# A change to a kernel

A Trainium2 kernel in raw Bass. Each change is traced through the code before it is run; then its result is given, and at the end why.

## The inputs

From the reference program:

~~~python
kernel_name = 'mk_vit_tower_d1_tok_img768_r4_b8002a'
~~~

The reference program's inputs, by name, type and shape:

~~~text
x: float32 [32, 3, 96, 96]
L0_tok_ln1_g: float32 [768]
L0_tok_ln1_b: float32 [768]
L0_tok_W: float32 [768, 192]
L0_tok_b: float32 [192]
L0_tok_ln2_g: float32 [192]
L0_tok_ln2_b: float32 [192]
L0_tok_cls_token: float32 [192]
L0_tok_pos_embed: float32 [1, 37, 192]
L0_attn_W_lin: float32 [576, 192]
L0_attn_b_lin: float32 [576]
L0_attn_conv_w: float32 [576, 1, 3]
L0_attn_conv_b: float32 [576]
L0_attn_W_out: float32 [192, 192]
L0_attn_b_out: float32 [192]
L0_attn_h_param: float32 [2, 192, 512]
L0_attn_win_b: float32 [1, 192, 1]
L0_attn_alphas: float32 [1, 192, 1]
L0_attn_Bmat: float32 [2, 1, 192, 1]
L0_ffn_input_ids: int32 [1, 512]
L0_ffn_gate_w: float32 [192, 8]
L0_ffn_gate_bias: float32 [8]
L0_ffn_w1: float32 [8, 192, 768]
L0_ffn_w2: float32 [8, 768, 192]
L0_ffn_w3: float32 [8, 192, 768]
L0_ffn_w1s: float32 [192, 768]
L0_ffn_w2s: float32 [768, 192]
L0_ffn_w3s: float32 [192, 768]
~~~

## The kernel

This version passes the check below. Parts that the changes do not touch are left out, as marked.

~~~python
from contextlib import ExitStack
import concourse.bass as bass
from concourse import mybir
ALU = mybir.AluOpType
ACT = mybir.ActivationFunctionType
F32 = mybir.dt.float32
F16 = mybir.dt.float16
I32 = mybir.dt.int32
AX = mybir.AxisListType
P = 128
B = 32
HB = 2
BH = B // HB
L = 37
LT = P // BH
TH = -(-L // LT)
LP = TH * LT
TILES = HB * TH
COLS = LP * BH
REAL = L * BH
PD = 768
FC = PD // P
D = 192
DT = D - P
ORDER = 2
PE_LAGS = (6, 9)
CB = REAL // 2
E = 8
I = 768
IC = I // P
EPS = 1e-5
LIMIT = 10.0
SILU_LIMIT = 9.999546021312975
SPLIT = COLS // 2
TOPK = 2
NX = E + 1
HI = I // 2
ROUTED = (TOPK * B * L + E * (P - 1)) // P
NT = TILES + ROUTED
GROUP = 4
GROUPS = (ROUTED - 2) // GROUP
assert TILES % 2 == 0 and ROUTED == GROUP * GROUPS + 2
ROW = 4 * P
SLOT = 6 * I + 2 * IC * D
W2_AT = 6 * I
CHUNKS = 3
CHUNK = 2 * I
RING = 3
KEPT = 5
C_BLIN, C_TAP, C_CONVB, C_ALPHA, C_WINB, C_BMAT = 0, 3, 12, 15, 16, 17
NCH = C_BMAT + ORDER
T_REAL, T_DOWN = 0, TILES
T_FULL, T_TILE = T_DOWN + TILES * E, T_DOWN + TILES * E + TILES
NTAB = T_TILE + (2 * B * L + E * (P - 1)) // P
def build(nc, xtok, xfeat, pos, ident, steps, w_in, g1, b1, rows, cls, wlin_m, wlin_t, chan_m, chan_t,
          hp_m, hp_t, wout_m, wout_t, gate_m, gate_t, gate_b, tables, upper, w1, w3, w2, out):
    with ExitStack() as ctx:
        def sb(name, shape, dt=F32):
            return ctx.enter_context(nc.sbuf_tensor(name, shape, dt))
        def sem(name):
            return ctx.enter_context(nc.semaphore(name))
        ps = ctx.enter_context(nc.psum_tensor("ps", [P, 8, 512], F32))
        ps_tok = ps[:, 0:6, :].rearrange("p (a b) (h n) -> p a (b h) n", a=HB, h=2)
        ps_flat = ps[:, :, :].rearrange("p b n -> p (b n)")
        def psum16(bank, n):
            return ps[:, bank, 0:n // 2].bitcast(F16)
        def cut(tensor, dt=F32):
            at = [0]
            def take(*shape, dtype=F32):
                n = 1
                for k in shape:
                    n *= k
                words = n // 2 if dtype == F16 else n
                view = tensor[:, at[0]:at[0] + words]
                at[0] += words
                assert at[0] <= tensor.shape[1], (at[0], tensor.shape)
                if dtype == F16:
                    view = view.bitcast(F16)
                if len(shape) == 1:
                    return view
                names = "abcd"[:len(shape)]
                return view.rearrange(f"p ({' '.join(names)}) -> p {' '.join(names)}", **dict(zip(names, shape)))
            return take
        id_sb = sb("id_sb", [P, P])
        id16 = sb("id16", [P, P], F16)
        ones = sb("ones", [P, P])
        zeros = sb("zeros", [P, ROW], F16)
        g1_sb = sb("g1_sb", [P, FC])
        b1_sb = sb("b1_sb", [P, FC])
        rows_sb = sb("rows_sb", [P, 4, D])
        cls_sb = sb("cls_sb", [BH, D])
        chan = [sb("chan_m_sb", [P, NCH]), sb("chan_t_sb", [P, NCH])]
        hp = [sb("hp_m_sb", [P, ORDER, L]), sb("hp_t_sb", [P, ORDER, L])]
        habs = [sb("habs_m", [P, ORDER, L]), sb("habs_t", [P, ORDER, L])]
        win = [sb("win_m", [P, L]), sb("win_t", [P, L])]
        hrec = sb("hrec", [P, ORDER, L])
        h0 = [sb("h0_m", [P, ORDER]), sb("h0_t", [P, ORDER])]
        step_sb = sb("step_sb", [P, L])
        gate = [sb("gate_m_sb", [P, E]), sb("gate_t_sb", [P, E])]
# ... lines 100 to 110 left out
        gr = sb("gr", [P, 4, TILES])
        tab = sb("tab", [P, NTAB])
        upper_sb = sb("upper_sb", [P, P])
        run = sb("run", [P, TILES + 1, E])
        tiles_of = sb("tiles_of", [P, E])
        first_tile = sb("first_tile", [P, E + 1])
        counts = sb("counts", [P, 2, TILES * E])
        scratch = sb("scratch", [P, ROUTED * E])
        wk = sb("wk", [P, TOPK, TILES])
        slot_f = sb("slot_f", [P, TOPK, TILES])
        slot_i = sb("slot_i", [P, TOPK, TILES], I32)
        place_f = sb("place_f", [1, ROUTED])
        place_i = sb("place_i", [1, ROUTED], I32)
        slots = sb("slots", [P, NX * SLOT // 2])
        w16 = slots[:, :].bitcast(F16)
        stage = sb("stage", [P, RING, CHUNK])
        LATE = 3
        take = cut(slots[:, (NX - LATE) * SLOT // 2:])
        u = [take(HB, COLS), take(1, COLS)]
        v = [take(HB, COLS), take(1, COLS)]
        z = [take(HB, COLS), take(1, COLS)]
        x = [[take(HB, COLS), take(1, COLS)] for _ in range(ORDER)]
        y = z
        x_at = (NX - LATE) * SLOT // 2 + 9 * COLS
        x_tok = [slots[:, x_at + 3 * COLS * i:x_at + 3 * COLS * (i + 1)].rearrange("p (t n) -> p t n", t=TILES) for i in range(ORDER)]
        u_flat = u_tok[:, :, :].rearrange("p t n -> p (t n)")
        soft = [[u_flat[:, 0:HB * COLS].rearrange("p (h n) -> p h n", h=HB),
                 u_flat[:, HB * COLS:].rearrange("p (h n) -> p h n", h=1)], x[0]]
        take = cut(slots[:, (NX - LATE) * SLOT // 2 + 3 * COLS:])
        xt = take(KEPT, PD)
        xf = take(KEPT, FC, P)
        gathered = slots[:, 0:TILES * TOPK * D].rearrange("p (t k n) -> p t k n", t=TILES, k=TOPK)
        front = sb("front", [P, 8832])
        take = cut(front)
        w_sb = take(FC, D)
        wg_sb = take(FC, D)
        b1_wide = take(FC, P)
        pos_sb = take(TH, D)
        colsum = take(D)
        shift = take(D)
        wlin = [take(3 * D), take(3 * D)]
        wout = [take(D), take(D)]
        diag = [take(2, PE_LAGS[0], P)]
        diag.append(cut(front)(2, PE_LAGS[1], P))
        take = cut(front)
        xr = take(TILES, ROW, dtype=F16)
        xs = take(2, ROW, dtype=F16)
        xT = take(2, 4, P, dtype=F16)
        sg = take(2, HI)
        uc = take(2, HI)
        hid = take(2, HI)
        hhl = take(2, 2, HI, dtype=F16)
        hT = take(2, 2, 2 * HI, dtype=F16)
        ybuf = take(2, D)
        x_rows = nc.dram_tensor("x_rows", [ROUTED * P, ROW], F16).ap()
        y_rows = nc.dram_tensor("y_rows", [ROUTED * P, D], F32).ap()
        names = """s_small s_front s_out ones_set dve_c act_c pool_c wg_ready win_exp hw_ready habs_ready hsum_ready
            cols_ready emb_ready emb_read var_ready std_ready utok_ready uT_ready u_ready zps_ready z_copied
            tap2_ready taps_done xT_ready exp_done rec_ready soft_ready sT_ready s_copied v_ready
            wout_ready o_ready gate_ps gexp gln gsq g1s g2s g3s pos_ready nmx_ready
            zero_set zero_out stats_done xhi_ready xlo_ready m_ready pre_ready pre_copied slots_ready place_ready s_scatter
            hi_split lo_split x_turned x_copied up_done silu_done clip_done h_ready hi_done lo_done h_turned ha_copied
            hb_copied down_done y_copied summed id16_set diag_ready v_base conv_ready s_turned h0_ready""".split()
        S = {n: sem(n) for n in names}
        (s_small, s_front, s_out, ones_set, dve_c, act_c, pool_c, wg_ready, win_exp, hw_ready, habs_ready, hsum_ready,
         cols_ready, emb_ready, emb_read, var_ready, std_ready, utok_ready, uT_ready, u_ready, zps_ready, z_copied,
         tap2_ready, taps_done, xT_ready, exp_done, rec_ready, soft_ready, sT_ready, s_copied, v_ready,
         wout_ready, o_ready, gate_ps, gexp, gln, gsq, g1s, g2s, g3s, pos_ready, nmx_ready,
         zero_set, zero_out, stats_done, xhi_ready, xlo_ready, m_ready, pre_ready, pre_copied, slots_ready, place_ready, s_scatter,
         hi_split, lo_split, x_turned, x_copied, up_done, silu_done, clip_done, h_ready, hi_done, lo_done, h_turned, ha_copied,
         hb_copied, down_done, y_copied, summed, id16_set, diag_ready, v_base, conv_ready, s_turned, h0_ready) = S.values()
        s_x = [sem(f"s_x{j}") for j in range(KEPT)]
        s_w = [sem(f"s_w{r}") for r in range(RING)]
        s_xs = [sem(f"s_xs{j}") for j in range(2)]
        s_y = [sem(f"s_y{j}") for j in range(2)]
        s_gather = [sem(f"s_gather{t}") for t in range(TILES)]
        block = ctx.enter_context(nc.Block())
        small = [(w_sb, w_in), (id_sb[:, :], ident), (g1_sb[:, :], g1), (b1_sb[:, :], b1), (rows_sb[:, :, :], rows),
                 (chan[0][:, :], chan_m), (chan[1][:, :], chan_t), (hp[0][:, :, :], hp_m), (hp[1][:, :, :], hp_t),
                 (step_sb[:, :], steps)]
        later = [(pos_sb, pos), (cls_sb[:, :], cls), (wlin[0], wlin_m), (wlin[1], wlin_t),
                 (wout[0], wout_m), (wout[1], wout_t), (gate[0][:, :], gate_m),
                 (gate[1][:, :], gate_t), (gateb_sb[:, :], gate_b), (tab[:, :], tables), (upper_sb[:, :], upper)]
        NSMALL = 16 * len(small)
        NFRONT = 16 * len(later)
        N_DMAS = (3, 3, 1)
        EARLY = (NX - LATE) * CHUNKS
        def half(hb):
            return slice(64 * hb, 64 * hb + 64)
        def weights(e, q):
            at = e * SLOT + (q * 3 * I if q < 2 else W2_AT)
            n = 3 if q < 2 else 2
            w = I if q < 2 else IC * D
            return w16[:, at:at + n * w].rearrange("p (a n) -> p a n", a=n)
        def loaded(eng, c):
            eng.wait_ge(s_w[c % RING], 16 * sum(N_DMAS[k % 3] for k in range(c + 1) if k % RING == c % RING))
        def at_least(eng, s, value):
            if not isinstance(value, int) or value > 0:
                eng.wait_ge(s, value)
        def load_chunk(eng, c):
            e, q = divmod(c, CHUNKS)
            r = c % RING
            if c >= RING:
                eng.wait_ge(lo_split, c - RING + 1)
            src = (w1, w3)[q] if q < 2 else w2
            if q < 2:
                eng.dma_start(stage[:, r, 0:I], src[e, 0:P, :]).then_inc(s_w[r], 16)
                for hb in range(HB):
                    eng.dma_start(stage[half(hb), r, I:2 * I], src[e, P:D, :]).then_inc(s_w[r], 16)
            else:
                eng.dma_start(stage[:, r, 0:IC * D].rearrange("p (c n) -> p c n", c=IC),
                             src[e].rearrange("(c p) n -> p c n", p=P)).then_inc(s_w[r], 16)
        @block.sync
        def _(sp):
            for dst, src in small:
                sp.dma_start(dst, src).then_inc(s_small, 16)
            def patches(t):
                k = t % KEPT
                if t >= KEPT:
                    sp.wait_ge(stats_done, t - KEPT + 1)
                    sp.wait_ge(emb_ready, t - KEPT + 1)
                sp.dma_start(xt[:, k, :], xtok[t]).then_inc(s_x[k], 16)
                sp.dma_start(xf[:, k, :, :], xfeat[t]).then_inc(s_x[k], 16)
            for t in range(KEPT):
                patches(t)
            for dst, src in later:
                sp.dma_start(dst, src).then_inc(s_front, 16)
            for c in range(RING):
                load_chunk(sp, c)
            for t in range(KEPT, TILES):
                patches(t)
            for c in range(RING, NX * CHUNKS):
                load_chunk(sp, c)
                if c == RING:
                    sp.wait_ge(zero_set, 1)
                    sp.dma_start(x_rows.rearrange("(s p) n -> p s n", p=P),
                                 zeros[:, :].rearrange("p (a n) -> p a n", a=1).to_broadcast([P, ROUTED, ROW])).then_inc(zero_out, 16)
            sp.wait_ge(s_scatter, 16 * TILES * TOPK)
            def load_x(s, par):
                sp.dma_start(xs[:, par, :], x_rows[bass.ts(s - TILES, P), :]).then_inc(s_xs[par], 16)
            def store_y(s, par):
                sp.wait_ge(y_copied, s + 1)
                sp.dma_start(y_rows[bass.ts(s - TILES, P), :], ybuf[:, par, :]).then_inc(s_y[par], 16)
            def tiles(s0, n, first=False, last=False):
                for i in range(n):
                    s = s0 + i
                    if not last:
                        sp.wait_ge(x_turned, s + 1)
                        load_x(s + 2, i % 2)
                    if not (first and i == 0):
                        store_y(s - 1, 1 - i % 2)
            load_x(TILES, 0)
            load_x(TILES + 1, 1)
            tiles(TILES, GROUP, first=True)
            with sp.Fori(1, GROUPS) as q:
                tiles(q * GROUP + TILES, GROUP)
            tiles(NT - 2, 2, last=True)
            store_y(NT - 1, 1)
            for hb in range(HB):
                for j in range(TH):
                    n = min(LT, L - j * LT)
                    sp.wait_ge(summed, hb * TH + j + 1)
                    sp.dma_start(out[hb * BH:(hb + 1) * BH, j * LT:j * LT + n, :].rearrange("b l e -> l b e"),
                                 h_tok[0:n * BH, hb * TH + j, :]).then_inc(s_out, 16)
            sp.wait_ge(s_out, 16 * TILES)
            sp.wait_ge(s_y[0], 8 * ROUTED)
            sp.wait_ge(s_y[1], 8 * ROUTED)
        @block.gpsimd
        def _(pool):
            chain = [0]
            def link(ins):
                chain[0] += 1
                ins.then_inc(pool_c, 1)
                pool.wait_ge(pool_c, chain[0])
            pool.memset(ones[:, :], 1.0).then_inc(ones_set, 1)
            pool.memset(zeros[:, :], 0.0).then_inc(zero_set, 1)
            pool.wait_ge(s_front, NFRONT)
            pool.tensor_copy(id16[:, :], id_sb[:, :]).then_inc(id16_set, 1)
            pool.wait_ge(id16_set, 1)
            link(pool.tensor_tensor(cls_sb[:, :], cls_sb[:, :], pos_sb[0:BH, 0, :], ALU.add))
            pool.tensor_tensor(pos_sb[:, :, :], pos_sb[:, :, :],
                               rows_sb[:, 2:3, :].to_broadcast([P, TH, D]), ALU.add).then_inc(pos_ready, 1)
            pool.wait_ge(pos_ready, 1)
            pool.tensor_tensor(wout[0][:, 0:P], wout[0][:, 0:P], id_sb[:, :], ALU.add).then_inc(wout_ready, 1)
            pool.wait_ge(wout_ready, 1)
            pool.tensor_tensor(wout[1][0:64, P:D], wout[1][0:64, P:D], id_sb[0:64, 0:64], ALU.add).then_inc(wout_ready, 1)
            pool.wait_ge(wout_ready, 2)
            pool.tensor_tensor(wout[1][64:P, P:D], wout[1][64:P, P:D], id_sb[64:P, 64:P], ALU.add).then_inc(wout_ready, 1)
            pool.wait_ge(wout_ready, 3)
            def split_low(c):
                e, q = divmod(c, CHUNKS)
                r = c % RING
                w = weights(e, q)
                n = I if q < 2 else IC * D
                loaded(pool, c)
                pool.wait_ge(hi_split, c + 1)
                if q < 2:
                    link(pool.tensor_tensor(w[64:P, 2, :], stage[64:P, r, I:2 * I], w[64:P, 2, :], ALU.subtract))
                pool.tensor_tensor(w[:, 1, :], stage[:, r, 0:n], w[:, 0, :], ALU.subtract).then_inc(lo_split, 1)
                pool.wait_ge(lo_split, c + 1)
            for c in range(NX * CHUNKS):
                split_low(c)
            pool.wait_ge(xlo_ready, 2 * HB)
            pool.wait_ge(slots_ready, 1)
            pool.wait_ge(zero_out, 16)
            for t in range(TILES):
                n = min(LT, L - (t % TH) * LT) * BH
                for k in range(TOPK):
                    pool.indirect_dma_start(x_rows, bass.IndirectOffsetOnAxis(slot_i[0:n, k, t:t + 1], 0),
                                            xr[0:n, t, :], None).then_inc(s_scatter, 16)
            pool.wait_ge(s_y[0], 8 * ROUTED)
            pool.wait_ge(s_y[1], 8 * ROUTED)
            for t in range(TILES):
                n = min(LT, L - (t % TH) * LT) * BH
                for k in range(TOPK):
                    pool.indirect_dma_start(gathered[0:n, t, k, :], None, y_rows,
                                            bass.IndirectOffsetOnAxis(slot_i[0:n, k, t:t + 1], 0)).then_inc(s_gather[t], 16)
        @block.scalar
        def _(act):
            chain = [0]
            def link(ins):
                chain[0] += 1
                ins.then_inc(act_c, 1)
                act.wait_ge(act_c, chain[0])
            act.wait_ge(s_small, NSMALL)
            for k in range(2):
                act.activation(win[k][:, :], step_sb[:, :], ACT.Exp, scale=chan[k][:, C_ALPHA:C_ALPHA + 1]).then_inc(win_exp, 1)
            done = [0]
            def split_high(n):
                for c in range(done[0], done[0] + n):
                    e, q = divmod(c, CHUNKS)
                    r = c % RING
                    loaded(act, c)
                    w = weights(e, q)
                    if q < 2:
                        act.activation(w[:, 0:3:2, :], stage[:, r, :].rearrange("p (a n) -> p a n", a=2), ACT.Copy).then_inc(hi_split, 1)
                    else:
                        act.activation(w[:, 0, :], stage[:, r, 0:IC * D], ACT.Copy).then_inc(hi_split, 1)
                done[0] += n
            act.wait_ge(hw_ready, 2)
            for k in range(2):
                act.activation(habs[k][:, :, :], hp[k][:, :, :], ACT.Abs).then_inc(habs_ready, 1)
            def sqrt(n):
                for hb in range(HB):
                    act.wait_ge(var_ready, 2 * n + hb + 1)
                    act.activation(std[:, hb * TH:(hb + 1) * TH], std[:, hb * TH:(hb + 1) * TH], ACT.Sqrt).then_inc(std_ready, 1)
            def diagonals(i):
                act.wait_ge(h0_ready, 2)
                for m in range(2):
                    for j in range(PE_LAGS[i]):
                        tap = hp[m][:, i, j:j + 1] if j else h0[m][:, i:i + 1]
                        act.activation(diag[i][:, m, j, :], id_sb[:, :], ACT.Copy, scale=tap).then_inc(diag_ready, 1)
# ... lines 363 to 370 left out
            def copy_uT(n, m, t):
                for hb in range(HB):
                    act.wait_ge(uT_ready, 2 * n + hb + 1)
                    act.activation(m[:, hb, :], ps_flat[:, hb * 2048:hb * 2048 + COLS], ACT.Copy).then_inc(u_ready, 1)
                    act.activation(t[half(hb), 0, :], ps_flat[half(hb), hb * 2048 + 1024:hb * 2048 + 1024 + COLS], ACT.Copy).then_inc(u_ready, 1)
# ... lines 376 to 392 left out
            def exps(i):
                act.wait_ge(nmx_ready, i + 1)
                for t in range(TILES):
                    act.activation(x_tok[i][:, t, :], ps_tok[:, t // TH, t % TH, 0:D], ACT.Exp, bias=mx[:, i, t:t + 1],
                                   accum_out=sums[:, i, t:t + 1]).then_inc(exp_done, 1)
            def scale_rows(i):
                act.wait_ge(rec_ready, i + 1)
                for t in range(TILES):
                    act.activation(x_tok[i][:, t, :], x_tok[i][:, t, :], ACT.Copy, scale=sums[:, i, t:t + 1]).then_inc(soft_ready, 1)
            def copy_back(i):
                for r in range(4):
                    act.wait_ge(s_turned, 4 * i + r + 1)
                    to = soft[i][0][:, r, :] if r < 2 else soft[i][1][half(r - 2), 0, :]
                    src = ps_flat[:, 3072:3072 + COLS] if r < 2 else ps_flat[half(r - 2), 3072:3072 + COLS]
                    act.activation(to, src, ACT.Copy).then_inc(s_copied, 1)
# ... lines 408 to 418 left out
            for hb in range(HB):
                ts = slice(hb * TH, (hb + 1) * TH)
                act.wait_ge(utok_ready, TILES + (hb + 1) * TH)
                act.activation(xr[:, ts, 0:P], u_tok[:, ts, 0:P], ACT.Copy).then_inc(xhi_ready, 1)
                for r in range(2):
                    ins = act.activation(xr[:, ts, P + r * DT:P + (r + 1) * DT], u_tok[:, ts, P:D], ACT.Copy)
                    if r:
                        ins.then_inc(xhi_ready, 1)
            copy_uT(1, u[0], u[1])
            act.wait_ge(g1s, 1)
# ... lines 429 to 435 left out
            def silu(s, hh):
                k = 2 * s + hh
                act.wait_ge(up_done, k + 1)
                at_least(act, h_ready, k - 1)
                act.activation(sg[:, hh, :], ps[:, hh, 0:HI], ACT.Silu).then_inc(silu_done, 1)
            def high(s, hh):
                k = 2 * s + hh
                act.wait_ge(h_ready, k + 1)
                at_least(act, h_turned, k - 1)
                act.activation(hhl[:, hh, 0, :], hid[:, hh, :], ACT.Copy).then_inc(hi_done, 1)
            def copy_x(s, par):
                act.wait_ge(x_turned, s + 1)
                at_least(act, up_done, 2 * s - 2)
                act.activation(xT[:, par, :, :].rearrange("p a n -> p (a n)"), psum16(6, ROW), ACT.Copy).then_inc(x_copied, 1)
            def copy_hb(s, par):
                act.wait_ge(h_turned, 2 * s + 2)
                at_least(act, down_done, s - 1)
                act.activation(hT[:, par, 1, :], psum16(5, 2 * HI), ACT.Copy).then_inc(hb_copied, 1)
            def tiles(s0, n, last=False):
                for i in range(n):
                    s, par = s0 + i, i % 2
                    silu(s, 0)
                    copy_hb(s - 1, 1 - par)
                    high(s, 0)
                    silu(s, 1)
                    if not (last and i == n - 1):
                        copy_x(s + 1, 1 - par)
                    high(s, 1)
# ... lines 464 to 481 left out
        def _(dve):
            chain = [0]
            def link(ins):
                chain[0] += 1
                ins.then_inc(dve_c, 1)
                dve.wait_ge(dve_c, chain[0])
            vr = [0]
            def norm_stats(src, hb, width, n):
                t0 = hb * TH
                for t in range(t0, t0 + TH):
# ... lines 492 to 498 left out
                    if n == 0:
                        ins.then_inc(stats_done, 1)
                        dve.wait_ge(stats_done, t + 1)
                    else:
                        link(ins)
                dve.tensor_scalar(std[:, t0:t0 + TH], mv[:, t0:t0 + TH, 1], EPS, None, ALU.add).then_inc(var_ready, 1)
            def norm_scale(hb, n):
                t0 = hb * TH
                dve.wait_ge(std_ready, 2 * n + hb + 1)
                link(dve.reciprocal(rstd[:, t0:t0 + TH], std[:, t0:t0 + TH]))
            dve.wait_ge(s_small, NSMALL)
            dve.wait_ge(ones_set, 1)
            for c in range(FC):
                dve.tensor_scalar(wg_sb[:, c, :], w_sb[:, c, :], g1_sb[:, c:c + 1], None, ALU.mult).then_inc(wg_ready, 1)
                dve.tensor_scalar(b1_wide[:, c, :], ones[:, :], b1_sb[:, c:c + 1], None, ALU.mult).then_inc(wg_ready, 1)
            dve.wait_ge(win_exp, 2)
            for k in range(2):
# ... lines 516 to 528 left out
            for hb in range(HB):
# ... lines 530 to 534 left out
                for t in range(t0, t0 + TH):
                    dve.tensor_scalar(u_tok[:, t, :], ps_tok[:, t // TH, t % TH, 0:D], rstd[:, t:t + 1], None, ALU.mult).then_inc(emb_read, 1)
                dve.wait_ge(emb_read, t0 + TH)
                for t in range(t0, t0 + TH):
# ... lines 539 to 561 left out
            def row_max(i):
                dve.wait_ge(xT_ready, i + 1)
                link(dve.tensor_reduce(mx[:, i, :].rearrange("p (h t) -> p h t", h=HB), ps_tok[:, :, 0:TH, 0:D], AX.X, ALU.max))
                dve.tensor_scalar(mx[:, i, :], mx[:, i, :], -1.0, None, ALU.mult).then_inc(nmx_ready, 1)
            def row_scale(i):
                dve.wait_ge(exp_done, TILES * (i + 1))
                dve.reciprocal(sums[:, i, :], sums[:, i, :]).then_inc(rec_ready, 1)
# ... lines 569 to 623 left out
            for hb in range(HB):
                ts = slice(hb * TH, (hb + 1) * TH)
                dve.wait_ge(xhi_ready, 2 * (hb + 1))
                dve.tensor_tensor(xr[:, ts, 2 * P:3 * P], u_tok[:, ts, 0:P], xr[:, ts, 0:P], ALU.subtract).then_inc(xlo_ready, 1)
                for r in range(2):
                    ins = dve.tensor_tensor(xr[:, ts, 3 * P + r * DT:3 * P + (r + 1) * DT], u_tok[:, ts, P:D],
                                            xr[:, ts, P:P + DT], ALU.subtract)
                    if r:
                        ins.then_inc(xlo_ready, 1)
            dve.wait_ge(gate_ps, 1)
            G = gs
# ... lines 635 to 637 left out
            dve.wait_ge(gexp, 1)
            dve.tensor_scalar(G[:, 2, :], G[:, 1, :], 1.0, None, ALU.add).then_inc(g2s, 1)
            dve.wait_ge(g2s, 1)
            link(dve.tensor_scalar(G[:, 8, :], G[:, 2, :], 1.0, None, ALU.subtract))
# ... lines 642 to 649 left out
            def v3(k):
                return G[:, k, :].rearrange("p (t e) -> p t e", e=E)
            def over(k):
                return gr[:, k, :].rearrange("p (t a) -> p t a", a=1).to_broadcast([P, TILES, E])
# ... lines 654 to 664 left out
            def chosen():
                real = tab[:, T_REAL:T_REAL + TILES].rearrange("p (t a) -> p t a", a=1).to_broadcast([P, TILES, E])
                for k in range(TOPK):
                    link(dve.tensor_tensor(v3(10 + k), v3(10 + k), real, ALU.mult))
                dve.tensor_tensor(G[:, 12, :], G[:, 10, :], G[:, 11, :], ALU.add).then_inc(m_ready, 1)
            def copy_counts():
                dve.wait_ge(pre_ready, 1)
                dve.tensor_copy(counts[:, :, :], ps[:, 7, 0:2 * TILES * E].rearrange("p (k n) -> p k n", k=2)).then_inc(pre_copied, 1)
                dve.wait_ge(pre_copied, 1)
            def sum_counts():
                link(dve.memset(run[:, 0, :], 0.0))
                for t in range(TILES):
                    link(dve.tensor_tensor(run[:, t + 1, :], run[:, t, :], counts[:, 1, t * E:(t + 1) * E], ALU.add))
            def first_tiles():
                sc = scratch[:, 0:E * TILES].rearrange("p (e k) -> p e k", e=E)
                link(dve.tensor_tensor(sc, run[:, TILES, :].rearrange("p (e a) -> p e a", a=1).to_broadcast([P, E, TILES]),
                                       tab[:, T_FULL:T_FULL + TILES].rearrange("p (a k) -> p a k", a=1).to_broadcast([P, E, TILES]), ALU.is_gt))
                link(dve.tensor_reduce(tiles_of[:, :], sc, AX.X, ALU.add))
                link(dve.memset(first_tile[:, 0:1], 0.0))
                for e in range(E):
                    link(dve.tensor_tensor(first_tile[:, e + 1:e + 2], first_tile[:, e:e + 1], tiles_of[:, e:e + 1], ALU.add))
            def token_slots():
                link(dve.tensor_tensor(G[:, 8, :], counts[:, 0, :], run[:, 0:TILES, :].rearrange("p t e -> p (t e)"), ALU.add))
                link(dve.tensor_scalar(gr[:, 0, 0:E], first_tile[:, 0:E], float(P), None, ALU.mult))
                link(dve.tensor_tensor(v3(8), v3(8), gr[:, 0, 0:E].rearrange("p (a e) -> p a e", a=1).to_broadcast([P, TILES, E]), ALU.add))
                for k in range(TOPK):
                    link(dve.tensor_tensor(G[:, 9, :], G[:, 8, :], G[:, 10 + k, :], ALU.mult))
                    link(dve.tensor_reduce(slot_f[:, k, :], v3(9), AX.X, ALU.add))
                dve.tensor_copy(slot_i[:, :, :], slot_f[:, :, :]).then_inc(slots_ready, 1)
            def tile_places():
                sc = scratch[0:1, :].rearrange("p (s e) -> p s e", s=ROUTED)
                link(dve.tensor_tensor(sc, tab[0:1, T_TILE:T_TILE + ROUTED].rearrange("p (s a) -> p s a", a=1).to_broadcast([1, ROUTED, E]),
                                       first_tile[0:1, 1:E + 1].rearrange("p (a e) -> p a e", a=1).to_broadcast([1, ROUTED, E]), ALU.is_ge))
                link(dve.tensor_reduce(place_f[:, :], sc, AX.X, ALU.add))
                link(dve.tensor_scalar(place_f[:, :], place_f[:, :], float(E - 1), 1.0, ALU.min, ALU.add))
                link(dve.tensor_scalar(place_f[:, :], place_f[:, :], float(SLOT), None, ALU.mult))
                dve.tensor_copy(place_i[:, :], place_f[:, :]).then_inc(place_ready, 1)
            def token_weights():
                for k in range(TOPK):
                    link(dve.tensor_tensor(G[:, 8, :], G[:, 10 + k, :], G[:, 5, :], ALU.mult))
                    link(dve.tensor_reduce(wk[:, k, :], v3(8), AX.X, ALU.add))
                link(dve.tensor_tensor(gr[:, 2, :], wk[:, 0, :], wk[:, 1, :], ALU.add))
                link(dve.tensor_scalar(gr[:, 2, :], gr[:, 2, :], 1e-6, None, ALU.max))
                link(dve.reciprocal(gr[:, 3, :], gr[:, 2, :]))
                for k in range(TOPK):
                    link(dve.tensor_tensor(wk[:, k, :], wk[:, k, :], gr[:, 3, :], ALU.mult))
            def clip(s, hh):
                dve.wait_ge(up_done, 2 * s + hh + 1)
                dve.tensor_scalar(uc[:, hh, :], ps[:, 2 + hh, 0:HI], LIMIT, -LIMIT, ALU.min, ALU.max).then_inc(clip_done, 1)
            def hidden(s, hh):
                k = 2 * s + hh
                dve.wait_ge(silu_done, k + 1)
                dve.wait_ge(clip_done, k + 1)
                at_least(dve, lo_done, k - 1)
                dve.scalar_tensor_tensor(out=hid[:, hh, :], in0=sg[:, hh, :], scalar=SILU_LIMIT, in1=uc[:, hh, :],
                                         op0=ALU.min, op1=ALU.mult).then_inc(h_ready, 1)
            def low(s, hh):
                k = 2 * s + hh
                dve.wait_ge(hi_done, k + 1)
                dve.tensor_tensor(hhl[:, hh, 1, :], hid[:, hh, :], hhl[:, hh, 0, :], ALU.subtract).then_inc(lo_done, 1)
            def copy_ha(s, par):
                dve.wait_ge(h_turned, 2 * s + 1)
                at_least(dve, down_done, s - 1)
                dve.tensor_copy(hT[:, par, 0, :], psum16(4, 2 * HI)).then_inc(ha_copied, 1)
            def add_y(s):
                dve.wait_ge(down_done, s + 1)
                dve.tensor_tensor(h_tok[:, s, :], h_tok[:, s, :], ps[:, 7, 0:D], ALU.add).then_inc(y_copied, 1)
            def copy_y(s, par, n_stored):
                dve.wait_ge(down_done, s + 1)
                at_least(dve, s_y[par], n_stored)
                dve.tensor_copy(ybuf[:, par, :], ps[:, 7, 0:D]).then_inc(y_copied, 1)
            def activate(s, hh):
                clip(s, hh)
                hidden(s, hh)
                low(s, hh)
            router = {(0, 0): lambda: largest(0), (0, 1): lambda: (largest(1), chosen()), (1, 0): lambda: (copy_counts(), sum_counts()),
                      (1, 1): lambda: (first_tiles(), token_slots()), (3, 1): tile_places, (4, 1): token_weights}
            for s in range(TILES):
                for hh in range(2):
                    activate(s, hh)
                    if hh == 1 and s > 0:
                        add_y(s - 1)
                    if hh == 1:
                        copy_ha(s, s % 2)
                    if (s, hh) in router:
                        router[s, hh]()
            def tiles(s0, n, stored=None):
                for i in range(n):
                    s, par = s0 + i, i % 2
                    activate(s, 0)
                    activate(s, 1)
                    if stored is None and i == 0:
                        add_y(s - 1)
                    else:
                        copy_y(s - 1, 1 - par, 16 * ((i - 1) // 2 + (0 if stored is None else stored)))
                    copy_ha(s, par)
            tiles(TILES, GROUP)
            with dve.Fori(1, GROUPS) as q:
                tiles(q * GROUP + TILES, GROUP, stored=q * (GROUP // 2))
            tiles(NT - 2, 2, stored=(ROUTED - 2) // 2)
            copy_y(NT - 1, 1, 16 * (ROUTED // 2 - 1))
            for t in range(TILES):
                n = min(LT, L - (t % TH) * LT) * BH
                dve.wait_ge(s_gather[t], 16 * TOPK)
                for k in range(TOPK):
                    ins = dve.scalar_tensor_tensor(out=h_tok[0:n, t, :], in0=gathered[0:n, t, k, :], scalar=wk[0:n, k, t:t + 1],
                                                   in1=h_tok[0:n, t, :], op0=ALU.mult, op1=ALU.add)
                    if k == TOPK - 1:
                        ins.then_inc(summed, 1)
                    else:
                        link(ins)
        @block.tensor
        def _(pe):
            def mm(o, lhsT, rhs, first, last):
                return pe.matmul(o, lhsT, rhs, start=first, stop=last, skip_group_check=True)
            pe.wait_ge(s_small, NSMALL)
            pe.wait_ge(ones_set, 1)
# ... lines 782 to 787 left out
            pe.wait_ge(habs_ready, 2)
            mm(ps[:, 7, 0:ORDER * L], ones[:, :], habs[0][:, :, :].rearrange("p o l -> p (o l)"), True, False)
            mm(ps[:, 7, 0:ORDER * L], ones[0:64, :], habs[1][0:64, :, :].rearrange("p o l -> p (o l)"), False, True).then_inc(hsum_ready, 1)
            for t in range(TILES):
                pe.wait_ge(s_x[t % KEPT], 32 * (t // KEPT + 1))
# ... lines 793 to 796 left out
            def transpose_tail(hb, o, t, src=u_tok):
                if hb == 0:
                    return pe.transpose(ps_flat[0:DT, o:o + P], src[:, t, P:D], id_sb[:, :])
                return pe.transpose(ps_flat[:, o:o + P], src[:, t, D - P:D], id_sb[:, :])
# ... lines 801 to 834 left out
            def to_tokens(i):
                for t in range(TILES):
                    hb, j = divmod(t, TH)
                    cs = slice(j * P, (j + 1) * P)
                    pe.transpose(ps_tok[:, hb, j, 0:P], x[i][0][:, hb, cs], id_sb[:, :])
                    last = pe.transpose(ps_tok[:, hb, j, P:D], x[i][1][half(hb), 0, cs], id_sb[half(hb), half(hb)])
                last.then_inc(xT_ready, 1)
# ... lines 842 to 881 left out
            for t in range(TILES):
                hb, j = divmod(t, TH)
                cs = slice(j * P, (j + 1) * P)
                mm(ps_tok[:, t // TH, t % TH, 0:D], v[0][:, hb, cs], wout[0][:, :], True, False)
                mm(ps_tok[:, t // TH, t % TH, 0:D], v[1][half(hb), 0, cs], wout[1][half(hb), :], False, True).then_inc(o_ready, 1)
            pe.wait_ge(var_ready, 8)
            transpose_u(1)
# ... lines 889 to 895 left out
            def count():
                pe.wait_ge(m_ready, 1)
                n8 = TILES * E
                mm(ps[:, 7, 0:n8], upper_sb[:, :], gs[:, 12, :], True, True)
                mm(ps[:, 7, n8:2 * n8], ones[:, :], gs[:, 12, :], True, True).then_inc(pre_ready, 1)
            def turn_x(s, rows):
                at_least(pe, x_copied, s)
                for a in range(4):
                    last = pe.transpose(psum16(6, ROW)[:, a * P:(a + 1) * P], rows[:, a * P:(a + 1) * P], id16[:, :])
                last.then_inc(x_turned, 1)
            def up(s, par, hh, place):
                pe.wait_ge(x_copied, s + 1)
                at_least(pe, h_ready, 2 * s + hh - 1)
                for n in range(2):
                    for i, (a, b) in enumerate(((0, 0), (0, 1), (2, 0), (1, 2), (3, 2))):
                        at = place + (n * 3 * I + b * I + hh * HI)
                        last = mm(ps[:, 2 * n + hh, 0:HI], xT[:, par, a, :], w16[:, bass.ds(at, HI)], i == 0, i == 4)
                last.then_inc(up_done, 1)
            def turn_h(s, hh):
                k = 2 * s + hh
                pe.wait_ge(lo_done, k + 1)
                at_least(pe, (ha_copied, hb_copied)[hh], s)
                for a in range(2 * IC // 2):
                    last = pe.transpose(psum16(4 + hh, 2 * HI)[:, a * P:(a + 1) * P],
                                        hhl[:, hh, :, :].rearrange("p a n -> p (a n)")[:, a * P:(a + 1) * P], id16[:, :])
                last.then_inc(h_turned, 1)
# ... lines 922 to 932 left out
            def place_of(s):
                return pe.value_load(place_i[0:1, bass.ds(s - TILES, 1)], min_val=0, max_val=E * SLOT)
            def turn_loaded(s, par, n):
                pe.wait_ge(s_xs[par], n)
                turn_x(s, xs[:, par, :])
            def turn_shared(s):
                pe.wait_ge(xlo_ready, 2 * (s // TH + 1))
                turn_x(s, xr[:, s, :])
            pe.wait_ge(id16_set, 1)
            turn_shared(0)
            pe.wait_ge(lo_split, CHUNKS)
            for s in range(TILES):
                up(s, s % 2, 0, 0)
# ... lines 946 to 954 left out
                if s > 0:
                    if s == 1:
                        pe.wait_ge(pre_copied, 1)
                    down(s - 1, 1 - s % 2, 0)
                turn_h(s, 0)
            pe.wait_ge(place_ready, 1)
            pe.wait_ge(lo_split, NX * CHUNKS)
            def tiles(s0, n, loads, first=False, last=False):
                here = place_of(s0)
                before = 0 if first else place_of(s0 - 1)
                for i in range(n):
                    s, par = s0 + i, i % 2
                    up(s, par, 0, here)
                    turn_h(s - 1, 1)
                    up(s, par, 1, here)
                    if not (last and i == n - 1):
                        turn_loaded(s + 1, 1 - par, 16 * (loads + (i + 1) // 2))
                    down(s - 1, 1 - par, before)
                    before = here
                    if i + 1 < n:
                        here = place_of(s + 1)
                    turn_h(s, 0)
# ... lines 977 to 982 left out
def kernel(**inputs):
# ... lines 984 to 987 left out
    f32 = np.float32
    def tiles(m):
        n = m.shape[2]
        padded = np.zeros((HB, LP, BH, n), f32)
        padded[:, :m.shape[1]] = m.reshape(HB, BH, m.shape[1], n).transpose(0, 2, 1, 3)
        return padded.reshape(TILES, P, n)
    def wide(row):
        return np.ascontiguousarray(np.broadcast_to(row, (P,) + row.shape))
    def split(m):
        return np.ascontiguousarray(m[:P]), np.concatenate([m[P:], m[P:]])
    patches = a["x"].reshape(B, 3, 6, 16, 6, 16).transpose(0, 2, 4, 3, 5, 1).reshape(B, 36, PD)
    patches = np.concatenate([np.zeros((B, 1, PD), f32), patches], axis=1)
    xtok = tiles(patches)
    pos = np.zeros((LP, D), f32)
    pos[:L] = a["L0_tok_pos_embed"][0]
    chan = np.concatenate([a["L0_attn_b_lin"].reshape(3, D).T,
                           a["L0_attn_conv_w"].reshape(3, D, 3).transpose(1, 0, 2).reshape(D, 9),
                           a["L0_attn_conv_b"].reshape(3, D).T, a["L0_attn_alphas"].reshape(D, 1),
                           a["L0_attn_win_b"].reshape(D, 1), a["L0_attn_Bmat"].reshape(ORDER, D).T], axis=1)
    ins = {
        "xtok": xtok,
        "xfeat": xtok.reshape(TILES, P, FC, P).transpose(0, 3, 2, 1),
        "pos": pos.reshape(TH, LT, 1, D).repeat(BH, 2).reshape(TH, P, D).transpose(1, 0, 2),
        "ident": np.eye(P, dtype=f32),
        "steps": wide(np.linspace(0.0, 1.0, 512, dtype=f32)[:L]),
        "w_in": a["L0_tok_W"].reshape(FC, P, D).transpose(1, 0, 2),
        "g1": a["L0_tok_ln1_g"].reshape(FC, P).T,
        "b1": a["L0_tok_ln1_b"].reshape(FC, P).T,
        "rows": wide(np.stack([a["L0_tok_b"], a["L0_tok_ln2_g"], a["L0_tok_ln2_b"], a["L0_attn_b_out"]])),
        "cls": np.broadcast_to(a["L0_tok_cls_token"], (BH, D)),
    }
    ins["wlin_m"], ins["wlin_t"] = split(a["L0_attn_W_lin"].T)
    ins["chan_m"], ins["chan_t"] = split(chan)
    ins["hp_m"], ins["hp_t"] = split(a["L0_attn_h_param"].transpose(1, 0, 2)[:, :, :L])
    ins["wout_m"], ins["wout_t"] = split(a["L0_attn_W_out"].T)
    ins["gate_m"], ins["gate_t"] = split(a["L0_ffn_gate_w"])
    ins["gate_b"] = wide(a["L0_ffn_gate_bias"])
    table = np.zeros((P, NTAB), f32)
    where = np.arange(P)[:, None] // BH + LT * (np.arange(TILES)[None, :] % TH)
    table[:, T_REAL:T_REAL + TILES] = where < L
    table[:, T_DOWN:T_FULL] = np.tile(np.arange(E, 0, -1), TILES)
    table[:, T_FULL:T_TILE] = P * np.arange(TILES)
    table[:, T_TILE:] = np.arange(ROUTED)
    ins["tables"] = table
    ins["upper"] = np.triu(np.ones((P, P), f32), 1)
    for n in ("w1", "w3", "w2"):
        ins[n] = np.concatenate([a["L0_ffn_" + n + "s"][None], a["L0_ffn_" + n]])
    nc = bacc.Bacc("TRN2", target_bir_lowering=False, num_devices=1)
    arrays, args = {}, []
    for name, m in ins.items():
        arrays["in_" + name] = np.ascontiguousarray(m)
        args.append(nc.dram_tensor("in_" + name, m.shape, F32, kind="ExternalInput").ap())
    args.append(nc.dram_tensor("out_0", (B, L, D), F32, kind="ExternalOutput").ap())
    build(nc, *args)
    r = run_bass_kernel_spmd(nc, [arrays], core_ids=[0])
    return r.results[0]["out_0"]
~~~

## The check

Each version is built for the chip and then run in the instruction-level simulator with its race detector on. The run must end, and the outputs must be finite and agree with the reference within bounds. A version can fail by a data race, a semaphore race, a deadlock, NaN or inf, wrong values, a read of memory that it has not written, or a refusal by the build. The simulator fills memory that was never written with NaN and refuses most reads of bytes that still belong to an earlier tile.

## Change 1, to the kernel above

~~~diff
--- before.py
+++ after.py
@@ -37,10 +37,11 @@
 HI = I // 2
 ROUTED = (TOPK * B * L + E * (P - 1)) // P
 NT = TILES + ROUTED
-GROUP = 4
+GROUP = 8
 GROUPS = (ROUTED - 2) // GROUP
 assert TILES % 2 == 0 and ROUTED == GROUP * GROUPS + 2
 ROW = 4 * P
+XW = ROW // 2 + 1
 SLOT = 6 * I + 2 * IC * D
 W2_AT = 6 * I
 CHUNKS = 3
@@ -51,7 +52,9 @@
 NCH = C_BMAT + ORDER
 T_REAL, T_DOWN = 0, TILES
 T_FULL, T_TILE = T_DOWN + TILES * E, T_DOWN + TILES * E + TILES
-NTAB = T_TILE + (2 * B * L + E * (P - 1)) // P
+T_ID = T_TILE + ROUTED
+T_PAD = T_ID + TILES
+NTAB = T_PAD + ROUTED
 def build(nc, xtok, xfeat, pos, ident, steps, w_in, g1, b1, rows, cls, wlin_m, wlin_t, chan_m, chan_t,
           hp_m, hp_t, wout_m, wout_t, gate_m, gate_t, gate_b, tables, upper, w1, w3, w2, out):
     with ExitStack() as ctx:
@@ -84,7 +87,7 @@
         id_sb = sb("id_sb", [P, P])
         id16 = sb("id16", [P, P], F16)
         ones = sb("ones", [P, P])
-        zeros = sb("zeros", [P, ROW], F16)
+        y_at = sb("y_at", [P, 4, 1], I32)
         g1_sb = sb("g1_sb", [P, FC])
         b1_sb = sb("b1_sb", [P, FC])
         rows_sb = sb("rows_sb", [P, 4, D])
@@ -139,6 +142,9 @@
         take = cut(slots[:, (NX - LATE) * SLOT // 2 + 3 * COLS:])
         xt = take(KEPT, PD)
         xf = take(KEPT, FC, P)
+        BLANK_IN = NX - LATE - 2
+        blank = slots[:, BLANK_IN * SLOT // 2:BLANK_IN * SLOT // 2 + ROUTED * XW].rearrange("p (s n) -> p s n", s=ROUTED)
+        assert ROUTED * XW <= SLOT
         gathered = slots[:, 0:TILES * TOPK * D].rearrange("p (t k n) -> p t k n", t=TILES, k=TOPK)
         front = sb("front", [P, 8832])
         take = cut(front)
@@ -153,8 +159,11 @@
         diag = [take(2, PE_LAGS[0], P)]
         diag.append(cut(front)(2, PE_LAGS[1], P))
         take = cut(front)
-        xr = take(TILES, ROW, dtype=F16)
-        xs = take(2, ROW, dtype=F16)
+        xr_words = take(TILES, XW)
+        xs_words = take(2, XW)
+        rows16 = front[:, 0:(TILES + 2) * XW].bitcast(F16).rearrange("p (t n) -> p t n", n=2 * XW)
+        xr = rows16[:, 0:TILES, :]
+        xs = rows16[:, TILES:, :]
         xT = take(2, 4, P, dtype=F16)
         sg = take(2, HI)
         uc = take(2, HI)
@@ -162,13 +171,13 @@
         hhl = take(2, 2, HI, dtype=F16)
         hT = take(2, 2, 2 * HI, dtype=F16)
         ybuf = take(2, D)
-        x_rows = nc.dram_tensor("x_rows", [ROUTED * P, ROW], F16).ap()
-        y_rows = nc.dram_tensor("y_rows", [ROUTED * P, D], F32).ap()
+        x_rows = nc.dram_tensor("x_rows", [ROUTED * P, XW], F32).ap()
+        y_rows = nc.dram_tensor("y_rows", [(TOPK * TILES + ROUTED) * P, D], F32).ap()
         names = """s_small s_front s_out ones_set dve_c act_c pool_c wg_ready win_exp hw_ready habs_ready hsum_ready
             cols_ready emb_ready emb_read var_ready std_ready utok_ready uT_ready u_ready zps_ready z_copied
             tap2_ready taps_done xT_ready exp_done rec_ready soft_ready sT_ready s_copied v_ready
             wout_ready o_ready gate_ps gexp gln gsq g1s g2s g3s pos_ready nmx_ready
-            zero_set zero_out stats_done xhi_ready xlo_ready m_ready pre_ready pre_copied slots_ready place_ready s_scatter
+            blank_set at_copied rows_cleared stats_done xhi_ready xlo_ready m_ready pre_ready pre_copied slots_ready place_ready s_scatter
             hi_split lo_split x_turned x_copied up_done silu_done clip_done h_ready hi_done lo_done h_turned ha_copied
             hb_copied down_done y_copied summed id16_set diag_ready v_base conv_ready s_turned h0_ready""".split()
         S = {n: sem(n) for n in names}
@@ -176,7 +185,7 @@
          cols_ready, emb_ready, emb_read, var_ready, std_ready, utok_ready, uT_ready, u_ready, zps_ready, z_copied,
          tap2_ready, taps_done, xT_ready, exp_done, rec_ready, soft_ready, sT_ready, s_copied, v_ready,
          wout_ready, o_ready, gate_ps, gexp, gln, gsq, g1s, g2s, g3s, pos_ready, nmx_ready,
-         zero_set, zero_out, stats_done, xhi_ready, xlo_ready, m_ready, pre_ready, pre_copied, slots_ready, place_ready, s_scatter,
+         blank_set, at_copied, rows_cleared, stats_done, xhi_ready, xlo_ready, m_ready, pre_ready, pre_copied, slots_ready, place_ready, s_scatter,
          hi_split, lo_split, x_turned, x_copied, up_done, silu_done, clip_done, h_ready, hi_done, lo_done, h_turned, ha_copied,
          hb_copied, down_done, y_copied, summed, id16_set, diag_ready, v_base, conv_ready, s_turned, h0_ready) = S.values()
         s_x = [sem(f"s_x{j}") for j in range(KEPT)]
@@ -242,30 +251,26 @@
             for c in range(RING, NX * CHUNKS):
                 load_chunk(sp, c)
                 if c == RING:
-                    sp.wait_ge(zero_set, 1)
-                    sp.dma_start(x_rows.rearrange("(s p) n -> p s n", p=P),
-                                 zeros[:, :].rearrange("p (a n) -> p a n", a=1).to_broadcast([P, ROUTED, ROW])).then_inc(zero_out, 16)
+                    sp.wait_ge(blank_set, 2)
+                    sp.dma_start(x_rows.rearrange("(s p) n -> p s n", p=P), blank).then_inc(rows_cleared, 16)
             sp.wait_ge(s_scatter, 16 * TILES * TOPK)
             def load_x(s, par):
-                sp.dma_start(xs[:, par, :], x_rows[bass.ts(s - TILES, P), :]).then_inc(s_xs[par], 16)
-            def store_y(s, par):
-                sp.wait_ge(y_copied, s + 1)
-                sp.dma_start(y_rows[bass.ts(s - TILES, P), :], ybuf[:, par, :]).then_inc(s_y[par], 16)
-            def tiles(s0, n, first=False, last=False):
+                sp.dma_start(xs_words[:, par, :], x_rows[bass.ts(s - TILES, P), :]).then_inc(s_xs[par], 16)
+            def tiles(s0, n):
                 for i in range(n):
-                    s = s0 + i
-                    if not last:
-                        sp.wait_ge(x_turned, s + 1)
-                        load_x(s + 2, i % 2)
-                    if not (first and i == 0):
-                        store_y(s - 1, 1 - i % 2)
+                    sp.wait_ge(at_copied, s0 + i - TILES + 1)
+                    load_x(s0 + i + 2, i % 2)
             load_x(TILES, 0)
             load_x(TILES + 1, 1)
-            tiles(TILES, GROUP, first=True)
+            tiles(TILES, GROUP)
             with sp.Fori(1, GROUPS) as q:
                 tiles(q * GROUP + TILES, GROUP)
-            tiles(NT - 2, 2, last=True)
-            store_y(NT - 1, 1)
+            for par in range(2):
+                sp.wait_ge(s_y[par], 8 * ROUTED)
+            for t in range(TILES):
+                n = min(LT, L - (t % TH) * LT) * BH
+                sp.dma_start(gathered[0:n, t, :, :],
+                             y_rows[0:TOPK * TILES * P, :].rearrange("(k t p) n -> p t k n", k=TOPK, t=TILES)[0:n, t, :, :]).then_inc(s_gather[t], 16)
             for hb in range(HB):
                 for j in range(TH):
                     n = min(LT, L - j * LT)
@@ -273,8 +278,6 @@
                     sp.dma_start(out[hb * BH:(hb + 1) * BH, j * LT:j * LT + n, :].rearrange("b l e -> l b e"),
                                  h_tok[0:n * BH, hb * TH + j, :]).then_inc(s_out, 16)
             sp.wait_ge(s_out, 16 * TILES)
-            sp.wait_ge(s_y[0], 8 * ROUTED)
-            sp.wait_ge(s_y[1], 8 * ROUTED)
         @block.gpsimd
         def _(pool):
             chain = [0]
@@ -283,10 +286,13 @@
                 ins.then_inc(pool_c, 1)
                 pool.wait_ge(pool_c, chain[0])
             pool.memset(ones[:, :], 1.0).then_inc(ones_set, 1)
-            pool.memset(zeros[:, :], 0.0).then_inc(zero_set, 1)
+            pool.memset(blank, 0.0).then_inc(blank_set, 1)
             pool.wait_ge(s_front, NFRONT)
             pool.tensor_copy(id16[:, :], id_sb[:, :]).then_inc(id16_set, 1)
             pool.wait_ge(id16_set, 1)
+            pool.wait_ge(blank_set, 1)
+            pool.tensor_copy(blank[:, :, XW - 1], tab[:, T_PAD:T_PAD + ROUTED]).then_inc(blank_set, 1)
+            pool.wait_ge(blank_set, 2)
             link(pool.tensor_tensor(cls_sb[:, :], cls_sb[:, :], pos_sb[0:BH, 0, :], ALU.add))
             pool.tensor_tensor(pos_sb[:, :, :], pos_sb[:, :, :],
                                rows_sb[:, 2:3, :].to_broadcast([P, TH, D]), ALU.add).then_inc(pos_ready, 1)
@@ -308,23 +314,41 @@
                     link(pool.tensor_tensor(w[64:P, 2, :], stage[64:P, r, I:2 * I], w[64:P, 2, :], ALU.subtract))
                 pool.tensor_tensor(w[:, 1, :], stage[:, r, 0:n], w[:, 0, :], ALU.subtract).then_inc(lo_split, 1)
                 pool.wait_ge(lo_split, c + 1)
-            for c in range(NX * CHUNKS):
+            def scatter(k, t):
+                n = min(LT, L - (t % TH) * LT) * BH
+                pool.indirect_dma_start(x_rows, bass.IndirectOffsetOnAxis(slot_i[0:n, k, t:t + 1], 0),
+                                        xr_words[0:n, t, :], None).then_inc(s_scatter, 16)
+            half_way = NX * CHUNKS - 2 * TOPK
+            for c in range(half_way):
                 split_low(c)
             pool.wait_ge(xlo_ready, 2 * HB)
+            link(pool.tensor_copy(xr_words[:, :, XW - 1], tab[:, T_ID:T_ID + TILES]))
             pool.wait_ge(slots_ready, 1)
-            pool.wait_ge(zero_out, 16)
-            for t in range(TILES):
-                n = min(LT, L - (t % TH) * LT) * BH
-                for k in range(TOPK):
-                    pool.indirect_dma_start(x_rows, bass.IndirectOffsetOnAxis(slot_i[0:n, k, t:t + 1], 0),
-                                            xr[0:n, t, :], None).then_inc(s_scatter, 16)
-            pool.wait_ge(s_y[0], 8 * ROUTED)
-            pool.wait_ge(s_y[1], 8 * ROUTED)
-            for t in range(TILES):
-                n = min(LT, L - (t % TH) * LT) * BH
-                for k in range(TOPK):
-                    pool.indirect_dma_start(gathered[0:n, t, k, :], None, y_rows,
-                                            bass.IndirectOffsetOnAxis(slot_i[0:n, k, t:t + 1], 0)).then_inc(s_gather[t], 16)
+            pool.wait_ge(rows_cleared, 16)
+            for k in range(TOPK):
+                for hb in range(HB):
+                    split_low(half_way + 2 * k + hb)
+                    if k == 1 and hb == 0:
+                        pool.wait_ge(s_scatter, 16 * TILES)
+                        link(pool.tensor_scalar(xr_words[:, :, XW - 1], xr_words[:, :, XW - 1], float(TILES * P), None, ALU.add))
+                    for j in range(TH):
+                        scatter(k, hb * TH + j)
+            def take_at(i):
+                pool.wait_ge(s_xs[i % 2], 16 * (i // 2 + 1))
+                pool.wait_ge(x_turned, TILES + i + 1)
+                if i >= 4:
+                    pool.wait_ge(s_y[i % 2], 16 * (i // 2 - 1))
+                pool.tensor_copy(y_at[:, i % 4, :], xs_words[:, i % 2, XW - 1:XW]).then_inc(at_copied, 1)
+            def store_y(i):
+                pool.wait_ge(y_copied, TILES + i + 1)
+                pool.wait_ge(at_copied, i + 1)
+                pool.indirect_dma_start(y_rows, bass.IndirectOffsetOnAxis(y_at[:, i % 4, :], 0), ybuf[:, i % 2, :], None).then_inc(s_y[i % 2], 16)
+            take_at(0)
+            take_at(1)
+            for i in range(ROUTED):
+                if i + 2 < ROUTED:
+                    take_at(i + 2)
+                store_y(i)
         @block.scalar
         def _(act):
             chain = [0]
@@ -341,6 +365,8 @@
                     e, q = divmod(c, CHUNKS)
                     r = c % RING
                     loaded(act, c)
+                    if c == BLANK_IN * CHUNKS:
+                        act.wait_ge(rows_cleared, 16)
                     w = weights(e, q)
                     if q < 2:
                         act.activation(w[:, 0:3:2, :], stage[:, r, :].rearrange("p (a n) -> p a n", a=2), ACT.Copy).then_inc(hi_split, 1)
@@ -1027,7 +1053,8 @@
     table[:, T_REAL:T_REAL + TILES] = where < L
     table[:, T_DOWN:T_FULL] = np.tile(np.arange(E, 0, -1), TILES)
     table[:, T_FULL:T_TILE] = P * np.arange(TILES)
-    table[:, T_TILE:] = np.arange(ROUTED)
+    table[:, T_TILE:T_ID] = np.arange(ROUTED)
+    table[:, T_ID:] = np.arange(P)[:, None] + P * np.concatenate([np.arange(TILES), TOPK * TILES + np.arange(ROUTED)])
     ins["tables"] = table
     ins["upper"] = np.triu(np.ones((P, P), f32), 1)
     for n in ("w1", "w3", "w2"):
~~~

### Trace

1. Hunks in order.
 - Constants: GROUP 4→8; XW=257; table columns T_ID and T_PAD; NTAB.
 - SBUF: `zeros` out, `y_at` in; `blank` laid over `slots`; xr/xs rows become 257 words, with word views `xr_words`, `xs_words`.
 - DRAM: x_rows becomes F32 with 257 columns; y_rows grows to 46*128 rows.
 - Semaphores: zero_set, zero_out replaced by blank_set, at_copied, rows_cleared.
 - sync: clears x_rows from `blank`; loads gated by at_copied; no stores; after s_y it issues the gather DMAs, incrementing s_gather[t]; final s_y waits move up.
 - gpsimd: fills `blank`, splits chunks in two parts, scatters x with an id word, scatters y through y_at; its gathers are removed.
 - scalar: wait on rows_cleared at chunk 12.
 - host: table contents.

2. Constants. TILES=10, COLS=640, ROUTED=3384//128=26, NT=36. GROUP=8 gives GROUPS=24//8=3 and 8*3+2=26, so the assert holds. T_TILE=100, T_ID=126, T_PAD=136, NTAB=162. The host fill of `table[:, T_ID:]` has 10+26=36 columns, which equals 162-126.

3. Does `blank` fit and stay clear of others? SLOT=6912, half is 3456 words. BLANK_IN=4, so it starts at 13824; 26*257=6682 words end at 20506, below 20736, where the late buffers begin. It lies over weight slots 4 and 5. Chunk 12 is the first written there, and `if c == BLANK_IN * CHUNKS: act.wait_ge(rows_cleared, 16)` precedes it. The low halves follow hi_split. The clear DMA itself waits blank_set 2: memset gives 1, the id copy after s_front gives 2. Sync reaches it after load_chunk(3), which needs only lo_split 1. No cycle and no overlap.

4. Does the front layout still fit? xr 2570, xs to 3084, xT to 3596, sg, uc, hid and hhl to 6668, hT to 8204, ybuf to 8588, under 8832. `rows16` has 12*257*2/514=12 rows and matches the word views. turn_x reads halves 0..511 of each row, which are words 0..255, so the id word 256 is never transposed. xs now reaches 12 words into pos_sb, but it is loaded only after all scatters.

5. Is the id word safe? The pool copy to `xr_words[:, :, XW - 1]` follows xlo_ready 4 and is linked. Scatters for k=0 issue 10 DMAs, 160 increments; `pool.wait_ge(s_scatter, 16 * TILES)` is exactly 160 before 1280 is added. The word k*1280+t*128+p is the y_rows row, and padding rows carry 128*(20+s)+p, up to 5887, below 5888. All are unique within a DMA, which the Trainium skill's DMA page requires of a scatter.

6. Can the pool stall at half_way=23? It waits slots_ready, from the DVE at shared tile 1. If scalar split chunk 26 before silu of tile 1, load_chunk(26) would need lo_split 24 and nothing would move. The scalar lines that place the last seven splits (464 to 481) are left out, so this is not decided here.

7. Routed loads. Sync waits at_copied 1 before loading tile 12, and at the end at_copied 24 before tile 35; 8+16 loads plus the first two make 26. take_at(i) waits x_turned TILES+i+1 and the s_xs count, so PE and pool have both read xs before the overwrite. The tensor_copy casts F32 to I32 inside SBUF, legal on GpSimd.

8. y stores. take_at(4), called before store_y(2), waits s_y[0] 16: only store 0 of that parity is out, so the count is exact. take_at(25) waits s_y[1] 16*11, stores 1 to 21, with 23 not yet issued. DVE copy_y for routed index j needs j//2 earlier completions: q=1, i=0 gives stored=4, 4-1=3, and j=7 gives 3. Last, j=25: 12. These agree with GROUP=8. For liveness, take_at(i+2) waits for a PE turn made before down(i), which needs nothing beyond stores already issued. No stall.

9. Gather geometry. Sync waits s_y[0] and s_y[1] at 8*26=208=16*13 each; 13 stores per parity reach that. The view "(k t p) n -> p t k n" cut to [0:n, t] is [n, 2, 192], matching gathered[0:n, t, :, :]. All rows read were written by step 5's mapping. gathered lies over slots 0 and 1, no longer read by PE once all y are copied.

10. Does the count on s_gather match its reader? The removed pool code was `for k in range(TOPK): pool.indirect_dma_start(gathered[0:n, t, k, :], ...).then_inc(s_gather[t], 16)`: two DMAs per t, 32 in total. The new sync code has one `sp.dma_start(gathered[0:n, t, :, :], ...).then_inc(s_gather[t], 16)` per t, covering both k. Total for each t: 16. A DMA's increment as written is 16 whatever its shape; the Trainium skill's DMA page says the engines and, on HWDGE, the issuing sequencer together supply just that full count.

11. The reader is the DVE's final loop: `dve.wait_ge(s_gather[t], 16 * TOPK)`, that is 32. Did the diff touch it? The scalar hunk ends with an offset of +26 (365 against 341, then two lines added), and the host hunk begins at 1053 against 1027, also +26. No hunk lies between, so the DVE line stands. No other printed line increments s_gather, and a semaphore list per t is used only for these gathers.

12. Consequence at t=0: s_gather[0] rises to 16 and stays. DVE waits for 32, never issues the scalar_tensor_tensor, and `summed` stays 0. Sync waits `sp.wait_ge(summed, 1)` for ever, so no out DMA is issued. This occurs on every schedule.

13. Weighing. The stall of step 6 rests on unseen lines and would give the same class of failure. The table, layouts, scatter ids and reuse of xs, y_at and ybuf close. The s_gather shortfall, 16 against 32, is certain and printed in full. The forecast is a hang at the final combine.

Verdict before the run: it deadlocks (chance of passing: 3 in 100).

### Result

The version failed with a data race.

~~~text
RaceCondition: Serialization hazard (Pool instruction with Q7 core 4 reading SBUF partitions 64-79 then Pool instruction with Q7 core 0 reading SBUF partitions 64-79): the earlier instruction completes at semaphore $153 >= 80 and engine Pool has only waited for $153 >= 0 when the current instruction issues; two Q7 cores both reading, or both writing, the same 16 SBUF partitions at the same time can corrupt data and hang the Pool engine (seen on trn2 hardware). Make the Pool engine wait for the earlier instruction's completion before it issues the current one.
Earlier instruction:
I-502 :  PL DMACopy out=[dt.float32@x_rows_set:[[257, 3328], [1, 257]]] in=[dt.float32@front_set+1028:[[8832, 80], [1, 257]], dt.int32@slot_i_set+4:[[20, 80], [1, 1]], R[Pool_last_index_500]] queue=qPoolDynamic mode=Copy oob_is_err=True cce_op=AluOpType.bypass single_packet=False ant_dge_precooked=False  update:S[s_scatter]+=16
Current instruction:
I-505 :  PL TensorTensor wait:S[hi_split]>=25 out=[dt.float16@slots_set+4038144:[[62208, 64], [1, 768]]] in=[dt.float32@stage_set+295680:[[4608, 64], [1, 768]], dt.float16@slots_set+4038144:[[62208, 64], [1, 768]]] op=AluOpType.subtract  update:S[pool_c]++1
~~~

## Trying a fix

The message pairs the k=0, t=4 scatter (80 partitions, complete at s_scatter 80) with chunk 24's subtract over partitions 64 to 127. On partitions 64-79 the scatter uses Q7 core 4, while the subtract counts cores from its start partition and uses core 0. `half_way` is 23, so the new loop issues five scatters, then `split_low(24)`, with no wait on s_scatter. Chunk 25 has the same shape after ten scatters: its wait for 160 stands one line too late. One repair is to wait for every scatter already issued, 80 and 160, before `split_low`; waiting there keeps the interleaving and serves every round. Steps 10 to 12 also hold: the single gather DMA gives s_gather[t] 16 while DVE asks 32, so that count is mended too.

~~~diff
--- before.py
+++ after.py
@@ -328,4 +328,5 @@
             for k in range(TOPK):
                 for hb in range(HB):
+                    at_least(pool, s_scatter, 16 * (k * TILES + hb * TH))
                     split_low(half_way + 2 * k + hb)
                     if k == 1 and hb == 0:
@@ -792,5 +793,5 @@
             for t in range(TILES):
                 n = min(LT, L - (t % TH) * LT) * BH
-                dve.wait_ge(s_gather[t], 16 * TOPK)
+                dve.wait_ge(s_gather[t], 16)
                 for k in range(TOPK):
                     ins = dve.scalar_tensor_tensor(out=h_tok[0:n, t, :], in0=gathered[0:n, t, k, :], scalar=wk[0:n, k, t:t + 1],
~~~

The waits become 0 (skipped), 80, 160 and 240, each exactly the increments of scatters already issued, so none can stall or count a later one. Chunks 24 and 25 then start with no scatter in flight; chunk 26 spans all partitions from 0. DVE now asks for the 16 that each gather supplies. The remaining risk is the routed loop at GROUP 8, whose PE calls are left out, and anything the early stop hid there. Chance of passing: 80 in 100.

The patched version passed the check.

The run confirms the two edits together: the race is gone and the outputs agree. Neither was run alone, so the DVE wait for 16 rests on the count, and nothing was run on a chip. The patch cures the fault but gives up overlap of scatters with chunks 24, 25 and 26. Its wait for 240 exceeds the need, since chunk 26 starts at partition 0. By the message's rule, a wait for the scatters issued so far, placed inside `split_low` under `if q < 2:`, should also do; that form was not run.

## Why change 1 failed

The deciding rule comes from the message: two Q7 cores must not both read, or both write, the same 16 partitions at once, even where the bytes differ. The Trainium skill's GPSIMD page adds that consecutive Pool instructions are no barrier between cores. Before the change, Pool finished every split, each behind its own `lo_split` wait, before its first scatter. A chip is exposed too: the message says the hazard was seen on trn2 hardware and can corrupt data or hang Pool.

The trace in hindsight. Step 5 fell short. Its count, "Scatters for k=0 issue 10 DMAs, 160 increments", is right, but it did not walk the Pool order up to the wait for 160. Two calls of `split_low(half_way + 2 * k + hb)` stand behind unfinished scatters in that stretch. Step 6 examined these splits only for a stall, which the passing run of the patched version rules out. No step asked which core serves which partitions.

Steps 10 to 12 found a real second fault by count, and the patched version mends it with `dve.wait_ge(s_gather[t], 16)`. The hang itself never showed in a run. Step 13 ranked it first although it lies at the end of the kernel, behind the scatters where the checker stopped.

To carry over. For each Pool instruction, indirect DMAs included, work out which Q7 core serves which 16 partitions; in a compute instruction the cores are counted from the operand's start partition. Where two different cores would both read, or both write, the same 16 partitions, make Pool wait for the earlier instruction's completion, even if the bytes differ. Check against every earlier instruction that may still be in flight, not only the one just before.
